# A change to a kernel

A Trainium2 kernel in raw Bass. Each change is traced through the code before it is run; then its result is given, and at the end why.

## The inputs

From the reference program:

~~~python
kernel_name = 'mk_prb_d1_jaxref_r4_3da668'
~~~

The reference program's inputs, by name, type and shape:

~~~text
L0_attn_x: float32 [4, 1024, 256]
L0_attn_gamma: float32 [256]
L0_attn_W_qkv: float32 [256, 3072]
L0_attn_W_gates: float32 [256, 16]
L0_attn_b_gates: float32 [16]
L0_attn_W_out: float32 [1024, 256]
L0_ffn_wqkv: float32 [2, 256, 1536]
L0_ffn_q_scale: float32 [2, 64]
L0_ffn_k_scale: float32 [2, 64]
L0_ffn_wo: float32 [2, 512, 256]
L0_ffn_ln_g: float32 [2, 256]
L0_ffn_ln_b: float32 [2, 256]
L0_ffn_w1: float32 [2, 256, 1364]
L0_ffn_b1: float32 [2, 1364]
L0_ffn_w2: float32 [2, 682, 256]
L0_ffn_b2: float32 [2, 256]
~~~

## The kernel

This version passes the check below. Parts that the changes do not touch are left out, as marked.

~~~python
from contextlib import ExitStack
import numpy as np
from concourse import mybir
F32 = mybir.dt.float32
F32R = mybir.dt.float32r
ALU = mybir.AluOpType
ACT = mybir.ActivationFunctionType
AXIS = mybir.AxisListType
P = 128
D = 256
CT = D // P
DH = 64
SEQ = 1024
BATCH = 4
TILES = 4
CHUNK = TILES * P
HALVES = SEQ // CHUNK
CHUNKS = BATCH * HALVES
PAIRS = 4
GROUP = 2 * PAIRS
GC = GROUP * DH
UNITS = 2 * PAIRS
HI, LO = 0, 1
PASSES = ((HI, HI), (HI, LO), (LO, HI))
MASKED = -1e30
VALUE, ZERO, VALUE_2 = range(3)
A_HEADS, A_WINDOW = 16, 64
A_GROUPS = A_HEADS // GROUP
A_INNER = A_HEADS * DH
def numbered(steps, sizes):
    first, n = {}, 0
    for step in steps:
        if step[0] in sizes:
# ... lines 34 to 36 left out
class Count:
    def __init__(self, sem, before, steps, sizes, unit=1, credit=0):
        self.sem, self.unit, self.credit = sem, unit, credit
        self.first0, self.before = numbered(before, sizes)
        self.first, self.each = numbered(steps, sizes)
    def number(self, it, step, i=0):
        return (self.first0 if it is None else self.first)[step] + i
    def past(self, it, step, i=0):
        return self.upto(it, self.number(it, step, i))
    def upto(self, it, n):
        if it is None:
            return self.credit + self.unit * (n + 1)
        return it * (self.unit * self.each) + (self.credit + self.unit * (self.before + n + 1))
def fill_steps(steps, sizes):
    return [(step, i) for step in steps if step[0] in sizes for i in range(sizes[step[0]])]
def key_tiles(half):
    for kt in range(-1 if half else 0, TILES):
# ... lines 54 to 73 stand in the diff
        minus_half = sb("minus_half", [P, TILES])
        x_tok = sb("x_tok", [P, TILES, D])
        xT = sb("xT", [P, 2, CT, CHUNK], F32R)
        q = sb("q", [P, A_GROUPS, PAIRS, CHUNK])
        o = sb("o", [P, A_GROUPS, 2, PAIRS, CHUNK], F32R)
        kT = sb("kT", [P, PAIRS, A_WINDOW + CHUNK])
# ... lines 80 to 87 stand in the diff
        mean_var = sb("mean_var", [P, TILES, 2])
        rstd = sb("rstd", [P, TILES])
        sumsq = sb("sumsq", [P, TILES])
# ... lines 91 to 144 stand in the diff
        hi_taken = count("hi_taken", highs)
        emptied = count("emptied", {kind: n for kind, n in fills.items() if kind not in wholes})
        copied = count("copied", wholes, credit=1)
        fills_before, fills_in = fill_steps(before, fills), fill_steps(steps, fills)
        def vacated(it, n):
            step, i = (fills_before if it is None else fills_in)[n]
            taken = copied if step[0] in wholes else emptied
            return taken.sem, taken.past(it, step, i)
# ... lines 153 to 159 stand in the diff
        o_emptied = count("o_emptied", {"values": 1}, credit=1)
        x_loaded = count("x_loaded", {"load_x": 1}, unit=16)
        bn_done = count("bn_done", {"norm_stats": 1})
        aggregated = count("aggregated", {"norm_stats": 1})
# ... lines 164 to 176 left out
        keys_back = count("keys_back", {"keys_back": 1}, unit=16, credit=1)
        y_loaded = count("y_loaded", {"load_y": 1}, unit=16)
        y_stored = count("y_stored", {"load_y": 1}, unit=16, credit=1)
        consts_loaded = nc.alloc_semaphore("a_consts_loaded")
# ... lines 181 to 187 stand in the diff
        zeroed = nc.alloc_semaphore("a_zeroed")
        CONSTS = 4
        pieces = []
# ... lines 191 to 201 left out
                return stages[i % 3][:, 0:shape[1]]
            return stages[i % 3][:, 0:shape[1] * shape[2]].rearrange("p (c n) -> p c n", n=shape[2])
        def prepared(it, h):
# ... lines 205 to 212 stand in the diff
            col = (2 * pair + head) * DH
            return values_of(half, group, tile)[:, col:col + DH]
        def like(source, place):
            if len(place.shape) == 2:
                return source[:]
            return source[:].rearrange("p (a b d) -> p a b d", a=place.shape[1], b=place.shape[2])
        block = ctx.enter_context(nc.Block())
# ... lines 220 to 226 stand in the diff
                sp.sem_inc(each.sem, 1)
            def load_x(it, h):
                if it is not None:
                    sp.wait_ge(filled.sem, filled.past(it, ("transpose_x", h - 1), CT - 1) if h else filled.upto(it, -1))
                sequence, half = prepared(it, h)
                sp.dma_start(x_tok[:], tokens_of(x, sequence, half)).then_inc(x_loaded.sem, 16)
            def store_normed(it, h):
                sp.wait_ge(x_normed.sem, x_normed.past(it, ("norm_apply", h)))
                sequence, half = prepared(it, h)
                sp.dma_start(tokens_of(normed, sequence, half, ahead=1), x_tok[:]).then_inc(normed_stored.sem, 16)
# ... lines 237 to 247 left out
            with sp.Fori(0, BATCH) as it:
                for step in steps:
# ... lines 250 to 254 left out
                    elif kind == "load_y":
                        sp.wait_ge(y_stored.sem, y_stored.upto(it, a - 1))
                        sp.sem_inc(sp_carried, 1)
                        sp.dma_start(y_tok[:], tokens_of(x, it, a)).then_inc(y_loaded.sem, 16)
                    elif kind == "keep_keys":
                        sp.wait_ge(copied.sem, copied.past(it, ("project_qk", a), 1) if a >= PAIRS else copied.upto(it, -1))
                        sp.sem_inc(sp_carried, 1)
                        sp.wait_ge(keys_kept.sem, keys_kept.upto(it, keys_kept.number(it, step) - 1))
# ... lines 263 to 274 stand in the diff
        @block.gpsimd
        def _(pool):
# ... lines 277 to 282 stand in the diff
            def rms_power(it, h):
                pool.wait_ge(ms_ready.sem, ms_ready.past(it, ("rms_scale", h)))
                nc.gpsimd.tensor_tensor(rms[:], rms[:], minus_half[:], ALU.pow).then_inc(rms_ready.sem, 1)
# ... lines 286 to 294 stand in the diff
                        power(it, a)
# ... lines 296 to 312 stand in the diff
        def _(pe):
            def take_bank(it, n):
                if n >= 3:
                    pe.wait_ge(*vacated(it, n - 3))
                elif it is not None:
                    pe.wait_ge(emptied.sem, emptied.upto(it, -1))
                    pe.wait_ge(copied.sem, copied.upto(it, -1))
                return bank[n % 3]
            def products(out, lhs, rhs, tiles):
                order = [(c, a, b) for c in range(tiles) for a, b in PASSES]
                for i, (c, a, b) in enumerate(order):
                    last = nc.tensor.matmul(out, lhs(c, a), rhs(c, b), start=(i == 0), stop=(i == len(order) - 1))
                return last
            def transpose_x(it, h):
                pe.wait_ge(x_ready.sem, x_ready.past(it, ("rms_apply", h)))
# ... lines 328 to 332 left out
            def gates(it, h):
# ... lines 334 to 339 left out
            def project_qk(it, a):
                k, pair = divmod(a, PAIRS)
                _, group = half_group(k)
                if k % A_GROUPS == 0 and pair == 0:
                    pe.wait_ge(emptied.sem, emptied.past(it, ("transpose_x", k // A_GROUPS - 1), CT - 1))
                for which in (0, 1):
                    out = take_bank(it, filled.number(it, ("project_qk", a), which))
                    col = which * A_INNER + (group * PAIRS + pair) * P
                    products(out[:], lambda c, part: wqkv[:, part, c, col:col + P], lambda c, part: xT[:, part, c, :],
                             CT).then_inc(filled.sem, 1)
            pe.wait_ge(consts_loaded, 16 * CONSTS)
            transpose_x(None, HALVES - 1)
            pe.wait_ge(stage_emptied, 5)
# ... lines 353 to 355 left out
            pe.wait_ge(stage_emptied, len(pieces))
            pe.wait_ge(zeroed, 1)
            with pe.Fori(0, BATCH) as it:
                for kind, a in steps:
# ... lines 360 to 413 stand in the diff
                        gates(it, a)
        def high_targets(it, kind, a):
            assert kind == "transpose_x"
            return [(lambda part, c=c: xT[:, part, c, :]) for c in range(CT)]
        def whole_targets(kind, a):
            if kind == "project_qk":
                k, pair = divmod(a, PAIRS)
# ... lines 421 to 430 stand in the diff
            act.sem_inc(copied.sem, 1)
            def take_high(it, kind, a):
                for i, place in enumerate(high_targets(it, kind, a)):
                    n = filled.number(it, (kind, a), i)
                    act.wait_ge(filled.sem, filled.upto(it, n))
                    nc.scalar.activation(place(HI), like(bank[n % 3], place(HI)), ACT.Copy).then_inc(hi_taken.sem, 1)
            def take_whole(it, kind, a):
                for i, place in enumerate(whole_targets(kind, a)):
# ... lines 439 to 444 stand in the diff
                    if it is not None or t:
                        act.wait_ge(squared.sem, squared.upto(it, squared.number(it, ("rms_sum", h), t) - 1))
                    nc.scalar.activation(square[:], x_tok[:, t, :], ACT.Square, accum_out=sumsq[:, t:t + 1]).then_inc(squared.sem, 1)
            def gates(it, h):
                act.wait_ge(gate_biased.sem, gate_biased.past(it, ("gates", h)))
                nc.scalar.activation(gate_in[:], gate_in[:], ACT.Exp, scale=-1.0).then_inc(gate_exped.sem, 1)
            for kind, a in before:
                if kind == "split":
                    act.wait_ge(staged[a % 3], 16 * (a // 3 + 1))
                    nc.scalar.activation(pieces[a][1], stage_of(a), ACT.Copy).then_inc(stage_hi_taken, 1)
# ... lines 455 to 462 left out
            with act.Fori(0, BATCH) as it:
                for kind, a in steps:
                    if kind == "project_qk" and PAIRS <= a < PAIRS * (A_GROUPS + 1):
# ... lines 466 to 478 stand in the diff
                    elif kind == "values":
                        _, group = half_group(a // PAIRS)
                        act.wait_ge(o_filled.sem, o_filled.past(it, (kind, a)))
                        nc.scalar.activation(o[:, group, HI, a % PAIRS, :], o_bank[:], ACT.Copy).then_inc(o_hi_taken.sem, 1)
# ... lines 483 to 487 left out
        def _(dve):
# ... lines 489 to 494 left out
            def norm_stats(it, h):
                dve.wait_ge(x_loaded.sem, x_loaded.past(it, ("load_x", h)))
# ... lines 497 to 499 left out
                dve.wait_ge(bn_done.sem, bn_done.past(it, ("norm_stats", h)))
# ... lines 501 to 504 left out
                dve.wait_ge(aggregated.sem, aggregated.past(it, ("norm_stats", h)))
                nc.vector.tensor_scalar(rstd[:], mean_var[:, :, 1], 1e-5, None, ALU.add).then_inc(var_ready.sem, 1)
            def norm_apply(it, h):
                dve.wait_ge(rstd_ready.sem, rstd_ready.past(it, ("norm_stats", h)))
# ... lines 509 to 512 left out
                dve.wait_ge(squared.sem, squared.past(it, ("rms_sum", h), TILES - 1))
                nc.vector.tensor_scalar(rms[:], sumsq[:], 1e-24, 1.0 / D, ALU.max, ALU.mult).then_inc(ms_ready.sem, 1)
            def rms_apply(it, h):
                dve.wait_ge(rms_ready.sem, rms_ready.past(it, ("rms_scale", h)))
                dve.wait_ge(normed_stored.sem, normed_stored.past(it, ("norm_apply", h)))
# ... lines 518 to 527 left out
                dve.wait_ge(gate_exped.sem, gate_exped.past(it, ("gates", h)))
                nc.vector.tensor_scalar(gate_in[:], gate_in[:], 1.0, None, ALU.add).then_inc(gate_plus_1.sem, 1)
                dve.wait_ge(gate_plus_1.sem, gate_plus_1.past(it, ("gates", h)))
# ... lines 531 to 533 left out
            for kind, a in before:
                if kind == "split":
                    _, hi, lo = pieces[a]
                    dve.wait_ge(stage_hi_taken, a + 1)
                    nc.vector.tensor_tensor(lo, stage_of(a), hi.bitcast(F32), ALU.subtract).then_inc(stage_emptied, 1)
                elif kind == "rms_apply":
                    dve.wait_ge(consts_loaded, 16 * CONSTS)
# ... lines 541 to 543 left out
                elif kind in highs:
                    take_low(None, kind, a)
# ... lines 546 to 580 stand in the diff
                        norm_apply(it, a)
                    elif kind == "rms_scale":
                        rms_scale(it, a)
# ... lines 584 to 587 left out
F_HEADS, F_WINDOW, F_DEPTH = 8, 128, 2
F_INNER = F_HEADS * DH
HID = D * 4 * 2 // 3
FH = 6
HT = -(-HID // FH)
# ... lines 593 to 596 left out
def ffn_phase(nc, layer, state_in, state_out, ahead_out, attended, wqkv_in, q_scale, k_scale, wo_in, ln_g, ln_b, w1_in, b1, w2_in, b2,
              masks, identity, tables_in):
    with ExitStack() as ctx:
        def sb(name, shape, dt=F32):
            return ctx.enter_context(nc.sbuf_tensor(f"f{layer}_{name}", shape, dt))
        NU = HALVES * UNITS
        wqkv = sb("wqkv", [P, 2, CT, 3 * F_INNER], F32R)
# ... lines 604 to 611 left out
        ident = sb("ident", [P, P])
        mask = sb("mask", [P, 2, 2 * P])
# ... lines 614 to 620 left out
        kT = sb("kT", [P, PAIRS, P + CHUNK])
        v = sb("v", [P, TILES, F_INNER])
        v_kept = sb("v_kept", [P, F_INNER])
        probT = sb("probT", [P, 2, 2 * TILES * P])
        u = sb("u", [P, 4, 2, CHUNK], F32R)
        prob = sb("prob", [P, 2, 2, 2, 2 * P])
# ... lines 627 to 635 left out
        neg_max = sb("neg_max", [P, 2, 2, 2])
        row_sum = sb("row_sum", [P, 2, 2, 2])
        row_inv = sb("row_inv", [P, 2, 2, 2])
        halves = prob[:].rearrange("p a b c d -> p (a b c d)").rearrange("p (s n) -> p s n", s=2)
        stages = [halves[:, 0], halves[:, 1], x1[:].rearrange("p t d -> p (t d)")]
        scores = [[ctx.enter_context(nc.psum_tensor(f"f{layer}_scores{i}{h}", [P, 2, 2 * P], F32)) for h in (0, 1)] for i in (0, 1)]
        bank = [ctx.enter_context(nc.psum_tensor(f"f{layer}_bank{i}", [P, 512], F32)) for i in range(3)]
        o_bank = ctx.enter_context(nc.psum_tensor(f"f{layer}_o_bank", [P, CHUNK], F32))
        y_banks = scores[1]
        steps = []
# ... lines 646 to 674 left out
        before = [("load_x", e), ("load_tables", e), ("split", 0), ("transpose_x", e), ("split", 1), ("split", 2), ("split", 3),
                  ("scale_tables", e), ("project_qk", t0), ("project_qk", t0 + 1), ("rope", t0), ("split", 4), ("project_qk", t0 + 2),
                  ("rope_sum", t0), ("rope", t0 + 1), ("split", 5), ("project_qk", t0 + 3), ("rope_sum", t0 + 1), ("rope", t0 + 2),
                  ("split", 6), ("transpose_qk", t0), ("project_v", e), ("rope_sum", t0 + 2), ("rope", t0 + 3), ("split", 7),
                  ("transpose_qk", t0 + 1), ("rope_sum", t0 + 3), ("split", 8), ("transpose_qk", t0 + 2), ("split", 9),
                  ("transpose_qk", t0 + 3), ("split", 10), ("split", 11)]
        def sem(name):
            return nc.alloc_semaphore(f"f{layer}_{name}")
        def count(name, sizes, unit=1, credit=0):
            return Count(sem(name), before, steps, sizes, unit, credit)
        fills = {"project_qk": 2, "project_v": TILES, "project_o": TILES, "transpose": 2, "transpose_x": CT, "transpose_h": CT,
                 "transpose_qk": 2, "up": 2}
        wholes = {kind: fills[kind] for kind in ("project_v", "transpose", "transpose_qk")}
        highs = {kind: n for kind, n in fills.items() if kind not in ("project_qk", "project_o", "up", *wholes)}
        filled = count("filled", fills)
        hi_taken = count("hi_taken", highs)
        emptied = count("emptied", {kind: n for kind, n in fills.items() if kind not in wholes})
        copied = count("copied", wholes, credit=1)
# ... lines 693 to 697 left out
        scored = count("scored", {"scores": 1})
        negated = count("negated", {"scores": 2})
        exped = count("exped", {"scores": 2}, credit=1)
        inverted = count("inverted", {"weigh": 1})
# ... lines 702 to 704 left out
        o_emptied = count("o_emptied", {"values": 1}, credit=1)
# ... lines 706 to 736 left out
        consts_loaded = sem("consts_loaded")
        staged = [sem(f"staged{i}") for i in range(3)]
        stage_hi_taken = sem("stage_hi_taken")
        stage_emptied = sem("stage_emptied")
        dve_carried, sp_carried, pool_carried = sem("dve_carried"), sem("sp_carried"), sem("pool_carried")
        zeroed = sem("zeroed")
        pieces = []
# ... lines 744 to 762 left out
        def values_of(half, tile):
            return v_kept[:] if tile < 0 or (half == 0 and tile == TILES - 1) else v[:, tile]
        def value_operand(half, tile, pair, head):
            col = (2 * pair + head) * DH
            return values_of(half, tile)[:, col:col + DH]
# ... lines 768 to 845 left out
                        sp.wait_ge(scored.sem, scored.past(it, ("scores", (a + 1) * UNITS - 1)))
# ... lines 847 to 882 left out
                pool.wait_ge(clamped.sem, clamped.past(it, ("project_qk", a)))
# ... lines 884 to 931 left out
            def take_bank(it, n):
                if n >= 3:
                    pe.wait_ge(*vacated(it, n - 3))
                elif it is not None:
                    pe.wait_ge(emptied.sem, emptied.upto(it, -1))
                    pe.wait_ge(copied.sem, copied.upto(it, -1))
                return bank[n % 3]
            def products(out, lhs, rhs, tiles):
                order = [(c, a, b) for c in range(tiles) for a, b in PASSES]
                for i, (c, a, b) in enumerate(order):
                    last = nc.tensor.matmul(out, lhs(c, a), rhs(c, b), start=(i == 0), stop=(i == len(order) - 1))
                return last
# ... lines 944 to 951 left out
                    pe.wait_ge(x_loaded.sem, x_loaded.past(it, ("load_x", a)))
# ... lines 953 to 992 left out
                        pe.wait_ge(exped.sem, exped.past(it, ("scores", a - 2), 1) if a >= 2 else exped.upto(it, -1))
# ... lines 994 to 1003 left out
                            pe.wait_ge(normalized.sem, normalized.past(it, ("weigh", a), head))
# ... lines 1005 to 1020 left out
                        pe.wait_ge(o_emptied.sem, o_emptied.past(it, ("values", PAIRS * (a + 1) - 1)))
# ... lines 1022 to 1041 left out
                            pe.wait_ge(exped.sem, exped.past(it, ("scores", (a // FH + 1) * UNITS - 1), 1))
# ... lines 1043 to 1072 left out
                        act.wait_ge(emptied.sem, emptied.past(it, ("project_qk", a - 1), which))
# ... lines 1074 to 1098 left out
                            act.wait_ge(negated.sem, negated.past(it, ("scores", a), head))
# ... lines 1100 to 1129 left out
                    dve.wait_ge(raw_taken.sem, raw_taken.past(it, ("project_qk", a), which))
                    nc.vector.tensor_reduce(norm[:, a % TILES, which, :], square[:, which, :].rearrange("p (h d) -> p h d", d=DH), AXIS.X,
                                            ALU.add).then_inc(emptied.sem, 1)
                dve.wait_ge(emptied.sem, emptied.past(it, ("project_qk", a), KEY))
# ... lines 1134 to 1145 left out
                dve.wait_ge(norm_ready.sem, norm_ready.past(it, ("project_qk", a)))
# ... lines 1147 to 1180 left out
                        dve.wait_ge(exped.sem, exped.past(it, ("scores", a), 1))
# ... lines 1182 to 1244 left out
def local_attention_program(nc, x, gamma, w_qkv, w_gates, b_gates, w_out, wqkv, q_scale, k_scale, wo, ln_g, ln_b, w1, b1, w2, b2,
# ... lines 1246 to 1248 left out
    attended = nc.dram_tensor("attended", [BATCH, SEQ, D], F32).ap()
# ... lines 1250 to 1253 left out
def window_masks(window):
    query, key = np.arange(P)[:, None], np.arange(2 * P)[None]
    distance = P + query - key
# ... lines 1257 to 1262 stand in the diff
    inv_freq = f(1) / f(10000) ** (half_idx / f(DH))
    t = np.arange(SEQ, dtype=f)
    freqs = t[:, None] * inv_freq[None, :]
    base = (half_idx + f(0.4 * DH)) / f(1.4 * DH)
    scale = base[None, :] ** ((t - SEQ // 2) / f(F_WINDOW // 2))[:, None]
    freqs, scale = (np.concatenate([a, a], axis=-1) for a in (freqs, scale))
# ... lines 1269 to 1272 left out
def kernel(L0_attn_x, L0_attn_gamma, L0_attn_W_qkv, L0_attn_W_gates, L0_attn_b_gates, L0_attn_W_out, L0_ffn_wqkv, L0_ffn_q_scale,
           L0_ffn_k_scale, L0_ffn_wo, L0_ffn_ln_g, L0_ffn_ln_b, L0_ffn_w1, L0_ffn_b1, L0_ffn_w2, L0_ffn_b2):
    import concourse.bacc as bacc
    from concourse.bass_utils import run_bass_kernel_spmd
    arrays = {
# ... lines 1278 to 1284 stand in the diff
    args = [nc.dram_tensor(name, a.shape, mybir.dt.from_np(a.dtype), kind="ExternalInput").ap() for name, a in arrays.items()]
    out = nc.dram_tensor("out", (BATCH, SEQ, D), F32, kind="ExternalOutput").ap()
    local_attention_program(nc, *args, out)
    return run_bass_kernel_spmd(nc, [arrays], core_ids=[0]).results[0]["out"]
~~~

## The check

Each version is built for the chip and then run in the instruction-level simulator with its race detector on. The run must end, and the outputs must be finite and agree with the reference within bounds. A version can fail by a data race, a semaphore race, a deadlock, NaN or inf, wrong values, a read of memory that it has not written, or a refusal by the build. The simulator fills memory that was never written with NaN and refuses most reads of bytes that still belong to an earlier tile.

## Change 1, to the kernel above

~~~diff
--- before.py
+++ after.py
@@ -54,20 +54,42 @@
         yield kt, max(2 * kt + 1, 0) * P, min(2 * kt + 3, 2 * TILES) * P, max(kt, 0) * P, min(kt + 2, TILES) * P
 def tokens_of(state, sequence, half, ahead=0):
     return state[sequence, ahead + half * CHUNK:ahead + (half + 1) * CHUNK, :].rearrange("(t p) d -> p t d", p=P)
+A_ORDER = [("scores", 0), ("softmax", 0), ("weigh", 0), ("keep_keys", 0), ("scores", 1), ("transpose", 0), ("softmax", 1), ("weigh", 1),
+           ("keep_keys", 1), ("project_v", 0), ("project_v", 1), ("project_v", 2), ("project_v", 3), ("load_x", 0), ("scores", 2), ("values", 0),
+           ("transpose", 1), ("softmax", 2), ("weigh", 2), ("keep_keys", 2), ("norm_stats", 0), ("norm_apply", 0), ("scores", 3), ("load_y", 0),
+           ("project_qk", 4), ("values", 1), ("transpose", 2), ("softmax", 3), ("weigh", 3), ("keep_keys", 3), ("rms_sum", 0), ("rms_scale", 0),
+           ("scores", 4), ("project_qk", 5), ("values", 2), ("transpose", 3), ("softmax", 4), ("weigh", 4), ("keep_keys", 4), ("keys_back", 8),
+           ("rms_apply", 0), ("scores", 5), ("project_qk", 6), ("values", 3), ("transpose", 4), ("softmax", 5), ("weigh", 5), ("keep_keys", 5),
+           ("keys_back", 9), ("project_v", 4), ("project_v", 5), ("project_v", 6), ("project_v", 7), ("scores", 6), ("values", 4),
+           ("project_qk", 7), ("project_out", 0), ("project_out", 1), ("project_out", 2), ("project_out", 3), ("transpose", 5), ("softmax", 6),
+           ("weigh", 6), ("keep_keys", 6), ("keys_back", 10), ("transpose_x", 0), ("gates", 0), ("scores", 7), ("project_qk", 8), ("values", 5),
+           ("transpose", 6), ("softmax", 7), ("weigh", 7), ("keep_keys", 7), ("keys_back", 11), ("scores", 8), ("project_qk", 9), ("values", 6),
+           ("transpose", 7), ("softmax", 8), ("weigh", 8), ("keys_back", 12), ("scores", 9), ("project_qk", 10), ("values", 7), ("transpose", 8),
+           ("softmax", 9), ("weigh", 9), ("keys_back", 13), ("project_v", 8), ("project_v", 9), ("project_v", 10), ("project_v", 11),
+           ("load_x", 1), ("scores", 10), ("values", 8), ("project_qk", 11), ("project_out", 4), ("project_out", 5), ("project_out", 6),
+           ("project_out", 7), ("transpose", 9), ("softmax", 10), ("weigh", 10), ("keys_back", 14), ("norm_stats", 1), ("norm_apply", 1),
+           ("scores", 11), ("load_y", 1), ("project_qk", 12), ("values", 9), ("transpose", 10), ("softmax", 11), ("weigh", 11),
+           ("keys_back", 15), ("rms_sum", 1), ("rms_scale", 1), ("scores", 12), ("project_qk", 13), ("values", 10), ("transpose", 11),
+           ("softmax", 12), ("weigh", 12), ("rms_apply", 1), ("scores", 13), ("project_qk", 14), ("values", 11), ("transpose", 12),
+           ("softmax", 13), ("weigh", 13), ("project_v", 12), ("project_v", 13), ("project_v", 14), ("project_v", 15), ("scores", 14),
+           ("values", 12), ("project_qk", 15), ("project_out", 8), ("project_out", 9), ("project_out", 10), ("project_out", 11),
+           ("transpose", 13), ("softmax", 14), ("weigh", 14), ("transpose_x", 1), ("gates", 1), ("scores", 15), ("project_qk", 16),
+           ("values", 13), ("transpose", 14), ("softmax", 15), ("weigh", 15), ("project_qk", 17), ("values", 14), ("transpose", 15),
+           ("project_qk", 18), ("values", 15), ("project_qk", 19), ("project_out", 12), ("project_out", 13), ("project_out", 14),
+           ("project_out", 15)]
 def attention_phase(nc, x, gamma, w_qkv, w_gates, b_gates, w_out, masks, identity, normed, hidden, attended):
     with ExitStack() as ctx:
         def sb(name, shape, dt=F32):
             return ctx.enter_context(nc.sbuf_tensor("a_" + name, shape, dt))
         BLOCKS = HALVES * A_GROUPS
-        NU = BLOCKS * UNITS
-        NP = BLOCKS * PAIRS
-        K0 = P - A_WINDOW
-        KEYS = A_WINDOW + P
+        BLOCK = A_WINDOW
+        SLOT = 3 * BLOCK
+        PROBS = TILES * SLOT + BLOCK
         wqkv = sb("wqkv", [P, 2, CT, 3 * A_INNER], F32R)
         wout = sb("wout", [P, 2, A_INNER // P, D], F32R)
         wgate = sb("wgate", [P, 2, CT, A_HEADS], F32R)
         ident = sb("ident", [P, P])
-        mask = sb("mask", [P, 2, KEYS])
+        mask = sb("mask", [P, 2, P])
         gamma_row = sb("gamma_row", [P, D])
         bgate_row = sb("bgate_row", [P, A_HEADS])
         zero_rows = sb("zero_rows", [BATCH, D])
@@ -80,8 +102,8 @@
         k_kept = sb("k_kept", [P, A_GROUPS, PAIRS, A_WINDOW])
         v = sb("v", [P, TILES, GC])
         v_kept = sb("v_kept", [P, A_GROUPS, GC])
-        probT = sb("probT", [P, 2, 2 * TILES * P])
-        prob = sb("prob", [P, 2, 2, 2, 2 * P])
+        probT = sb("probT", [P, 2, 2, PROBS])
+        prob = sb("prob", [P, 2, 2, TILES, P])
         y_tok = sb("y_tok", [P, TILES, D])
         square = sb("square", [P, D], mybir.dt.bfloat16)
         bn = sb("bn", [P, TILES, 6])
@@ -91,54 +113,22 @@
         rms = sb("rms", [P, TILES])
         gate_in = sb("gate_in", [P, TILES, A_HEADS])
         gate = sb("gate", [P, HALVES, TILES, A_HEADS])
-        neg_max = sb("neg_max", [P, 2, 2, 2])
-        row_sum = sb("row_sum", [P, 2, 2, 2])
-        row_inv = sb("row_inv", [P, 2, 2, 2])
+        neg_max = sb("neg_max", [P, 2, 2, TILES])
+        row_sum = sb("row_sum", [P, 2, 2, TILES])
+        row_inv = sb("row_inv", [P, 2, 2, TILES])
         halves = prob[:].rearrange("p a b c d -> p (a b c d)").rearrange("p (s n) -> p s n", s=2)
         stages = [halves[:, 0], halves[:, 1], y_tok[:].rearrange("p t d -> p (t d)")]
-        scores = [[ctx.enter_context(nc.psum_tensor(f"a_scores{i}{h}", [P, 2, 2 * P], F32)) for h in (0, 1)] for i in (0, 1)]
+        scores = [[ctx.enter_context(nc.psum_tensor(f"a_scores{i}{h}", [P, TILES, P], F32)) for h in (0, 1)] for i in (0, 1)]
         bank = [ctx.enter_context(nc.psum_tensor(f"a_bank{i}", [P, 512], F32)) for i in range(3)]
         o_bank = ctx.enter_context(nc.psum_tensor("a_o_bank", [P, CHUNK], F32))
-        prepare = {2: "load_x", 4: "norm_stats", 5: "norm_apply", 6: "rms_sum", 7: "rms_scale", 9: "rms_apply",
-                   12: "transpose_x", 13: "gates"}
-        steps = []
-        for s in range(NU + 3):
-            k, r = divmod(s, UNITS)
-            if s < NU:
-                steps.append(("scores", s))
-            if s % (2 * UNITS) == 6 and s < NU:
-                steps.append(("load_y", s // (2 * UNITS)))
-            if r == 6:
-                steps.append(("project_qk", PAIRS * (k + 1)))
-            elif r in (0, 2) and k >= 1:
-                steps.append(("project_qk", PAIRS * k + 1 + r // 2))
-            if r == 4 and k >= 1:
-                steps.append(("project_out", k - 1))
-            if s >= 4 and s % 2 == 0:
-                steps.append(("values", (s - 4) // 2))
-            if r == 4 and k >= 1:
-                steps.append(("project_qk", PAIRS * k + 3))
-            if 2 <= s < NU + 2:
-                steps.append(("transpose", s - 2))
-            if s < NU:
-                steps += [("softmax", s), ("weigh", s)]
-            if r % 2 == 1 and k < A_GROUPS:
-                steps.append(("keep_keys", s // 2))
-            if r % 2 == 1 and A_GROUPS - 1 <= k < BLOCKS - 1:
-                steps.append(("keys_back", PAIRS * (k + 1) + r // 2))
-            if r == 2 and k < BLOCKS:
-                steps.append(("project_v", k))
-            for h in range(HALVES):
-                if s - 2 * UNITS * h in prepare:
-                    steps.append((prepare[s - 2 * UNITS * h], h))
-        steps += [("project_qk", PAIRS * BLOCKS + 3), ("project_out", BLOCKS - 1)]
+        steps = list(A_ORDER)
         e, a0 = HALVES - 1, PAIRS * BLOCKS
         before = [("load_x", e), ("norm_stats", e), ("norm_apply", e), ("rms_sum", e), ("rms_scale", e), ("split", 0), ("rms_apply", e),
                   ("split", 1), ("transpose_x", e), ("split", 2), ("split", 3), ("split", 4), ("gates", e), ("project_qk", a0), ("split", 5),
                   ("project_qk", a0 + 1), ("split", 6), ("project_qk", a0 + 2), ("split", 7), ("project_qk", a0 + 3), ("split", 8)]
         def count(name, sizes, unit=1, credit=0):
             return Count(nc.alloc_semaphore("a_" + name), before, steps, sizes, unit, credit)
-        fills = {"project_qk": 2, "project_v": TILES, "project_out": TILES, "transpose": 2, "transpose_x": CT, "gates": 1}
+        fills = {"project_qk": 2, "project_v": 1, "project_out": 1, "transpose": 2, "transpose_x": CT, "gates": 1}
         wholes = {kind: fills[kind] for kind in ("project_qk", "project_v", "transpose")}
         highs = {kind: n for kind, n in fills.items() if kind not in ("project_out", "gates", *wholes)}
         filled = count("filled", fills)
@@ -153,7 +143,7 @@
         scored = count("scored", {"scores": 1})
         negated = count("negated", {"scores": 2})
         exped = count("exped", {"scores": 2}, credit=1)
-        inverted = count("inverted", {"weigh": 1})
+        inverted = count("inverted", {"weigh": 2})
         normalized = count("normalized", {"weigh": 2})
         o_filled = count("o_filled", {"values": 1})
         o_hi_taken = count("o_hi_taken", {"values": 1})
@@ -181,7 +171,7 @@
         staged = [nc.alloc_semaphore(f"a_staged{i}") for i in range(3)]
         stage_hi_taken = nc.alloc_semaphore("a_stage_hi_taken")
         stage_emptied = nc.alloc_semaphore("a_stage_emptied")
-        dve_carried, sp_carried, pool_carried = (nc.alloc_semaphore(f"a_{name}_carried") for name in ("dve", "sp", "pool"))
+        dve_carried, sp_carried, pool_carried, pe_carried = (nc.alloc_semaphore(f"a_{name}_carried") for name in ("dve", "sp", "pool", "pe"))
         zero_rows_ready = nc.alloc_semaphore("a_zero_rows_ready")
         zero_rows_stored = nc.alloc_semaphore("a_zero_rows_stored")
         exponent_ready = nc.alloc_semaphore("a_exponent_ready")
@@ -205,8 +195,12 @@
             return 0 if it is None else (it + (h + 1) // HALVES) % BATCH, (h + 1) % HALVES
         def half_group(k):
             return (k // A_GROUPS) % HALVES, k % A_GROUPS
-        def unit_place(u):
-            return u // UNITS, u % UNITS // 2, 2 * (u % 2)
+        def blocks_of(row):
+            return row.rearrange("p (t s c) -> p t s c", t=TILES, c=BLOCK)
+        def lower_probs(head, turn):
+            return blocks_of(probT[0:BLOCK, turn, head, BLOCK:PROBS])[:, :, 0:2, :]
+        def upper_probs(head, turn):
+            return blocks_of(probT[BLOCK:P, turn, head, 0:PROBS - BLOCK])[:, :, 0:3:2, :]
         def values_of(half, group, tile):
             return v_kept[:, group] if tile < 0 or (half == 0 and tile == TILES - 1) else v[:, tile]
         def value_operand(half, group, tile, pair, head):
@@ -220,7 +214,7 @@
         @block.sync
         def _(sp):
             sp.dma_start(ident[:], identity).then_inc(consts_loaded, 16)
-            sp.dma_start(mask[:], masks.rearrange("s p k -> p s k")[:, :, K0:2 * P]).then_inc(consts_loaded, 16)
+            sp.dma_start(mask[:], masks.rearrange("s p k -> p s k")).then_inc(consts_loaded, 16)
             sp.dma_start(gamma_row[:], gamma.unsqueeze(0).broadcast_to([P, D])).then_inc(consts_loaded, 16)
             sp.dma_start(bgate_row[:], b_gates.unsqueeze(0).broadcast_to([P, A_HEADS])).then_inc(consts_loaded, 16)
             for each in (y_stored, keys_kept, keys_back):
@@ -263,12 +257,12 @@
                         sp.dma_start(k_kept[:, a // PAIRS, a % PAIRS, :], kT[:, a % PAIRS, CHUNK:CHUNK + A_WINDOW]).then_inc(keys_kept.sem, 16)
                     elif kind == "keys_back":
                         k, pair = divmod(a, PAIRS)
-                        sp.wait_ge(scored.sem, scored.past(it, ("scores", UNITS * (k - 1) + 2 * pair + 1)))
+                        sp.wait_ge(scored.sem, scored.past(it, ("scores", PAIRS * (k - 1) + pair)))
                         sp.wait_ge(keys_back.sem, keys_back.upto(it, keys_back.number(it, step) - 1))
                         sp.dma_start(kT[:, pair, 0:A_WINDOW], k_kept[:, k % A_GROUPS, pair, :]).then_inc(keys_back.sem, 16)
-                    elif kind == "project_out" and a % A_GROUPS == A_GROUPS - 1:
-                        sp.wait_ge(emptied.sem, emptied.past(it, step, TILES - 1))
-                        sp.dma_start(tokens_of(attended, it, a // A_GROUPS), y_tok[:]).then_inc(y_stored.sem, 16)
+                    elif kind == "project_out" and a // TILES % A_GROUPS == A_GROUPS - 1 and a % TILES == TILES - 1:
+                        sp.wait_ge(emptied.sem, emptied.past(it, step))
+                        sp.dma_start(tokens_of(attended, it, a // (A_GROUPS * TILES)), y_tok[:]).then_inc(y_stored.sem, 16)
             sp.wait_ge(y_stored.sem, y_stored.upto(BATCH, -1))
             sp.wait_ge(normed_stored.sem, normed_stored.upto(BATCH, -1))
             sp.wait_ge(zero_rows_stored, 16 * 2)
@@ -277,6 +271,8 @@
             pool.memset(zero_rows[:], 0.0).then_inc(zero_rows_ready, 1)
             pool.memset(minus_half[:], -0.5).then_inc(exponent_ready, 1)
             pool.memset(kT[:, :, 0:A_WINDOW], 0.0)
+            pool.memset(v_kept[:], 0.0)
+            pool.memset(probT[:], 0.0).then_inc(zeroed, 1)
             def power(it, h):
                 pool.wait_ge(var_ready.sem, var_ready.past(it, ("norm_stats", h)))
                 nc.gpsimd.tensor_tensor(rstd[:], rstd[:], minus_half[:], ALU.pow).then_inc(rstd_ready.sem, 1)
@@ -286,9 +282,6 @@
             pool.wait_ge(exponent_ready, 1)
             power(None, HALVES - 1)
             rms_power(None, HALVES - 1)
-            pool.wait_ge(stage_emptied, len(pieces))
-            pool.memset(prob[:, :, :, :, 0:K0], 0.0).then_inc(zeroed, 1)
-            pool.wait_ge(zeroed, 1)
             with pool.Fori(0, BATCH) as it:
                 for kind, a in steps:
                     if kind == "norm_stats":
@@ -296,17 +289,17 @@
                     elif kind == "rms_scale":
                         rms_power(it, a)
                     elif kind == "weigh":
-                        k, pair, tile = unit_place(a)
+                        k, pair = divmod(a, PAIRS)
                         half, group = half_group(k)
-                        if a % (2 * UNITS) == 0:
+                        if a % (A_GROUPS * PAIRS) == 0:
                             pool.wait_ge(gated.sem, gated.upto(it, half - 1))
-                        pool.wait_ge(inverted.sem, inverted.past(it, (kind, a)))
-                        pool.sem_inc(pool_carried, 1)
                         for head in (0, 1):
                             h = group * GROUP + 2 * pair + head
-                            for t in (0, 1):
-                                part = prob[:, a % 2, head, t, K0:2 * P]
-                                last = nc.gpsimd.tensor_scalar(part, part, row_inv[:, a % 2, head, t:t + 1], gate[:, half, tile + t, h:h + 1],
+                            pool.wait_ge(inverted.sem, inverted.past(it, (kind, a), head))
+                            pool.sem_inc(pool_carried, 1)
+                            for t in range(TILES):
+                                part = prob[:, a % 2, head, t, :]
+                                last = nc.gpsimd.tensor_scalar(part, part, row_inv[:, a % 2, head, t:t + 1], gate[:, half, t, h:h + 1],
                                                                ALU.mult, ALU.mult)
                             last.then_inc(normalized.sem, 1)
         @block.tensor
@@ -360,54 +353,61 @@
                     if kind == "project_qk":
                         project_qk(it, a)
                     elif kind == "scores":
-                        k, pair, tile = unit_place(a)
+                        k, pair = divmod(a, PAIRS)
                         half, group = half_group(k)
-                        if tile == 0:
-                            pe.wait_ge(copied.sem, copied.past(it, ("project_qk", PAIRS * k + pair), 1) if k else copied.upto(it, -1))
-                            if half:
-                                pe.wait_ge(keys_back.sem, keys_back.past(it, ("keys_back", PAIRS * k + pair)))
+                        pe.wait_ge(copied.sem, copied.past(it, ("project_qk", PAIRS * k + pair), 1) if k else copied.upto(it, -1))
+                        if half:
+                            pe.wait_ge(keys_back.sem, keys_back.past(it, ("keys_back", PAIRS * k + pair)))
                         pe.wait_ge(exped.sem, exped.past(it, ("scores", a - 2), 1) if a >= 2 else exped.upto(it, -1))
-                        for t in (0, 1):
-                            col = (tile + t) * P
-                            for head in (0, 1):
-                                rows = slice(DH * head, DH * (head + 1))
-                                mm = nc.tensor.matmul(scores[a % 2][head][:, t, K0:2 * P], q[rows, group, pair, col:col + P],
-                                                      kT[rows, pair, col:col + KEYS], start=True, stop=True)
+                        pe.sem_inc(pe_carried, 1)
+                        for t in range(TILES):
+                            for b in (0, 1):
+                                col = t * P + b * BLOCK
+                                for head in (0, 1):
+                                    rows = slice(DH * head, DH * (head + 1))
+                                    keys = kT[rows, pair, col:col + P].rearrange("p (s c) -> p s c", c=BLOCK)
+                                    out = scores[a % 2][head][b * BLOCK:(b + 1) * BLOCK, t, :].rearrange("p (s c) -> p s c", c=BLOCK)
+                                    mm = nc.tensor.matmul(out, q[rows, group, pair, col:col + BLOCK], keys if b else keys[:, ::-1, :],
+                                                          start=True, stop=True)
                         mm.then_inc(scored.sem, 1)
                     elif kind == "transpose":
                         for head in (0, 1):
                             out = take_bank(it, filled.number(it, (kind, a), head))
                             pe.wait_ge(normalized.sem, normalized.past(it, ("weigh", a), head))
-                            for j in range(4):
-                                last = nc.tensor.transpose(out[:, j * P:(j + 1) * P], prob[:, a % 2, head, j // 2, (j % 2) * P:(j % 2 + 1) * P],
-                                                           ident[:])
+                            for t in range(TILES):
+                                last = nc.tensor.transpose(out[:, t * P:(t + 1) * P], prob[:, a % 2, head, t, :], ident[:])
                             last.then_inc(filled.sem, 1)
                     elif kind == "values":
                         k, pair = divmod(a, PAIRS)
                         half, group = half_group(k)
-                        pe.wait_ge(copied.sem, copied.past(it, ("transpose", 2 * a + 1), 1))
+                        if pair == 0:
+                            pe.wait_ge(copied.sem, copied.past(it, ("project_v", TILES * k + TILES - 1)))
+                        pe.wait_ge(copied.sem, copied.past(it, ("transpose", a), 1))
                         pe.wait_ge(o_emptied.sem, o_emptied.upto(it, a - 1))
-                        order = list(key_tiles(half))
-                        for i, (tile, p0, p1, o0, o1) in enumerate(order):
+                        order = [(t, BLOCK + t * SLOT, t * P, min(SLOT, CHUNK - t * P)) for t in range(TILES)]
+                        if half:
+                            order = [(-1, 0, 0, BLOCK)] + order
+                        for i, (tile, p0, o0, n) in enumerate(order):
                             for head in (0, 1):
-                                mm = nc.tensor.matmul(o_bank[DH * head:DH * (head + 1), o0:o1], value_operand(half, group, tile, pair, head),
-                                                      probT[:, head, p0:p1], start=(i == 0), stop=(i == len(order) - 1),
+                                mm = nc.tensor.matmul(o_bank[DH * head:DH * (head + 1), o0:o0 + n], value_operand(half, group, tile, pair, head),
+                                                      probT[:, a % 2, head, p0:p0 + n], start=(i == 0), stop=(i == len(order) - 1),
                                                       skip_group_check=True)
                         mm.then_inc(o_filled.sem, 1)
                     elif kind == "project_v":
-                        _, group = half_group(a)
-                        for t in range(TILES):
-                            out = take_bank(it, filled.number(it, (kind, a), t))
-                            col = 2 * A_INNER + group * GC
-                            products(out[:], lambda c, part: xT[:, part, c, t * P:(t + 1) * P], lambda c, part: wqkv[:, part, c, col:col + GC],
-                                     CT).then_inc(filled.sem, 1)
+                        k, t = divmod(a, TILES)
+                        _, group = half_group(k)
+                        out = take_bank(it, filled.number(it, (kind, a)))
+                        col = 2 * A_INNER + group * GC
+                        products(out[:], lambda c, part: xT[:, part, c, t * P:(t + 1) * P], lambda c, part: wqkv[:, part, c, col:col + GC],
+                                 CT).then_inc(filled.sem, 1)
                     elif kind == "project_out":
-                        _, group = half_group(a)
-                        pe.wait_ge(o_emptied.sem, o_emptied.past(it, ("values", PAIRS * (a + 1) - 1)))
-                        for t in range(TILES):
-                            out = take_bank(it, filled.number(it, (kind, a), t))
-                            products(out[:, 0:D], lambda c, part: o[:, group, part, c, t * P:(t + 1) * P],
-                                     lambda c, part: wout[:, part, group * PAIRS + c, :], PAIRS).then_inc(filled.sem, 1)
+                        k, t = divmod(a, TILES)
+                        _, group = half_group(k)
+                        if t == 0:
+                            pe.wait_ge(o_emptied.sem, o_emptied.past(it, ("values", PAIRS * (k + 1) - 1)))
+                        out = take_bank(it, filled.number(it, (kind, a)))
+                        products(out[:, 0:D], lambda c, part: o[:, group, part, c, t * P:(t + 1) * P],
+                                 lambda c, part: wout[:, part, group * PAIRS + c, :], PAIRS).then_inc(filled.sem, 1)
                     elif kind == "transpose_x":
                         transpose_x(it, a)
                     elif kind == "gates":
@@ -421,10 +421,8 @@
                 _, group = half_group(k)
                 return [q[:, group, pair, :], kT[:, pair, A_WINDOW:A_WINDOW + CHUNK]]
             if kind == "project_v":
-                half, group = half_group(a)
-                return [values_of(half, group, t) for t in range(TILES)]
-            assert kind == "transpose"
-            return [probT[:, head, a % 2 * 4 * P:(a % 2 + 1) * 4 * P] for head in (0, 1)]
+                k, t = divmod(a, TILES)
+                return [values_of(*half_group(k), t)]
         @block.scalar
         def _(act):
             act.sem_inc(exped.sem, 1)
@@ -439,6 +437,12 @@
                     n = filled.number(it, (kind, a), i)
                     act.wait_ge(filled.sem, filled.upto(it, n))
                     nc.scalar.activation(place, bank[n % 3][:], ACT.Copy).then_inc(copied.sem, 1)
+            def take_probs(it, a):
+                for head in (0, 1):
+                    n = filled.number(it, ("transpose", a), head)
+                    act.wait_ge(filled.sem, filled.upto(it, n))
+                    nc.scalar.activation(lower_probs(head, a % 2), blocks_of(bank[n % 3][0:BLOCK]), ACT.Copy)
+                    nc.scalar.activation(upper_probs(head, a % 2), blocks_of(bank[n % 3][BLOCK:P]), ACT.Copy).then_inc(copied.sem, 1)
             def rms_sum(it, h):
                 act.wait_ge(x_normed.sem, x_normed.past(it, ("norm_apply", h)))
                 for t in range(TILES):
@@ -466,13 +470,15 @@
                         act.wait_ge(keys_kept.sem, keys_kept.past(it, ("keep_keys", a - PAIRS)))
                     if kind in highs:
                         take_high(it, kind, a)
+                    elif kind == "transpose":
+                        take_probs(it, a)
                     elif kind in wholes:
                         take_whole(it, kind, a)
                     elif kind == "softmax":
                         for head in (0, 1):
                             act.wait_ge(negated.sem, negated.past(it, ("scores", a), head))
-                            for t in (0, 1):
-                                e = nc.scalar.activation(prob[:, a % 2, head, t, K0:2 * P], scores[a % 2][head][:, t, K0:2 * P], ACT.Exp,
+                            for t in range(TILES):
+                                e = nc.scalar.activation(prob[:, a % 2, head, t, :], scores[a % 2][head][:, t, :], ACT.Exp,
                                                          bias=neg_max[:, a % 2, head, t:t + 1], scale=-1.0,
                                                          accum_out=row_sum[:, a % 2, head, t:t + 1])
                             e.then_inc(exped.sem, 1)
@@ -546,35 +552,35 @@
             with dve.Fori(0, BATCH) as it:
                 for kind, a in steps:
                     if kind == "scores":
-                        k, _, tile = unit_place(a)
-                        half, _ = half_group(k)
+                        half, _ = half_group(a // PAIRS)
                         dve.wait_ge(scored.sem, scored.past(it, (kind, a)))
                         dve.sem_inc(dve_carried, 1)
                         for head in (0, 1):
-                            for t in (0, 1):
-                                s = scores[a % 2][head][:, t, K0:2 * P]
-                                m = nc.vector.tensor_tensor_reduce(out=s, in0=s, in1=mask[:, min(half * TILES + tile + t, 1)], scale=-DH ** -0.5,
+                            for t in range(TILES):
+                                s = scores[a % 2][head][:, t, :]
+                                m = nc.vector.tensor_tensor_reduce(out=s, in0=s, in1=mask[:, min(half * TILES + t, 1)], scale=-DH ** -0.5,
                                                                    scalar=3e38, op0=ALU.add, op1=ALU.min,
                                                                    accum_out=neg_max[:, a % 2, head, t:t + 1])
                             m.then_inc(negated.sem, 1)
                     elif kind in highs:
                         take_low(it, kind, a)
                     elif kind == "weigh":
-                        dve.wait_ge(exped.sem, exped.past(it, ("scores", a), 1))
-                        nc.vector.reciprocal(row_inv[:, a % 2], row_sum[:, a % 2]).then_inc(inverted.sem, 1)
+                        for head in (0, 1):
+                            dve.wait_ge(exped.sem, exped.past(it, ("scores", a), head))
+                            nc.vector.reciprocal(row_inv[:, a % 2, head], row_sum[:, a % 2, head]).then_inc(inverted.sem, 1)
                     elif kind == "values":
                         _, group = half_group(a // PAIRS)
                         dve.wait_ge(o_hi_taken.sem, o_hi_taken.past(it, (kind, a)))
                         nc.vector.tensor_tensor(o[:, group, LO, a % PAIRS, :], o_bank[:], o[:, group, HI, a % PAIRS, :].bitcast(F32),
                                                 ALU.subtract).then_inc(o_emptied.sem, 1)
                     elif kind == "project_out":
-                        half, group = half_group(a)
-                        if group == 0:
+                        k, t = divmod(a, TILES)
+                        half, group = half_group(k)
+                        if group == 0 and t == 0:
                             dve.wait_ge(y_loaded.sem, y_loaded.past(it, ("load_y", half)))
-                        for t in range(TILES):
-                            n = filled.number(it, (kind, a), t)
-                            dve.wait_ge(filled.sem, filled.upto(it, n))
-                            nc.vector.tensor_tensor(y_tok[:, t, :], bank[n % 3][:, 0:D], y_tok[:, t, :], ALU.add).then_inc(emptied.sem, 1)
+                        n = filled.number(it, (kind, a))
+                        dve.wait_ge(filled.sem, filled.upto(it, n))
+                        nc.vector.tensor_tensor(y_tok[:, t, :], bank[n % 3][:, 0:D], y_tok[:, t, :], ALU.add).then_inc(emptied.sem, 1)
                     elif kind == "norm_stats":
                         norm_stats(it, a)
                     elif kind == "norm_apply":
@@ -1257,6 +1263,13 @@
     other = np.where((distance >= 0) & (distance <= window), 0.0, MASKED)
     first = np.where(key < P, MASKED, other)
     return np.stack([first, other]).astype(np.float32)
+def block_masks():
+    query, key = np.arange(P)[:, None], np.arange(P)[None]
+    place = np.where(query < A_WINDOW, (key + A_WINDOW) % P, key)
+    distance = A_WINDOW + query % A_WINDOW - place
+    other = np.where((distance >= 0) & (distance <= A_WINDOW), 0.0, MASKED)
+    first = np.where((query < A_WINDOW) & (place < A_WINDOW), MASKED, other)
+    return np.stack([first, other]).astype(np.float32)
 def rotary_tables():
     f = np.float32
     half_idx = np.arange(0, DH, 2, dtype=f)
@@ -1278,7 +1291,7 @@
         "x": L0_attn_x, "gamma": L0_attn_gamma, "w_qkv": L0_attn_W_qkv, "w_gates": L0_attn_W_gates, "b_gates": L0_attn_b_gates,
         "w_out": L0_attn_W_out, "wqkv": L0_ffn_wqkv, "q_scale": L0_ffn_q_scale, "k_scale": L0_ffn_k_scale, "wo": L0_ffn_wo,
         "ln_g": L0_ffn_ln_g, "ln_b": L0_ffn_ln_b, "w1": L0_ffn_w1, "b1": L0_ffn_b1, "w2": L0_ffn_w2, "b2": L0_ffn_b2,
-        "gated_masks": window_masks(A_WINDOW), "layer_masks": window_masks(F_WINDOW), "identity": np.eye(P, dtype=np.float32),
+        "gated_masks": block_masks(), "layer_masks": window_masks(F_WINDOW), "identity": np.eye(P, dtype=np.float32),
         "tables": rotary_tables()}
     arrays = {f"in_{name}": np.ascontiguousarray(a) for name, a in arrays.items()}
     nc = bacc.Bacc("TRN2", target_bir_lowering=False, num_devices=1)
~~~

### Trace

1. Hunks in order.
 - `A_ORDER` replaces the generated `steps`, and `BLOCK`=64, `SLOT`=192, `PROBS`=832 appear.
 - `mask` is [P,2,128]. `probT` is [P,2,2,832]. `prob` is [P,2,2,4,128]. The statistics hold four tiles, and each `scores` tensor is [P,4,128].
 - `project_v` and `project_out` fill one bank per step. `inverted` counts 2 per weigh, and `pe_carried` is new.
 - `lower_probs` and `upper_probs` are new. The mask DMA takes whole rows, and `keys_back` and the y store are re-indexed.
 - Pool zeroes `v_kept` and `probT` early. The wait on `stage_emptied` and the `prob` memset go.
 - PE scores, transposes, values and projections are rewritten, with matching ACT and DVE loops and `block_masks`.

2. Space. `probT` grows from 8192 to 13312 bytes per partition, `mask` shrinks by 512, and the three statistics grow by 96. The large tensors are wqkv 49152, o 32768, wout 16384, q 16384, probT 13312, kT 9216, and xT, v and prob 8192 each. With the remainder the sum is about 182000 bytes, against roughly 208 KiB usable. PSUM is four scores banks of 2 KiB, three `bank` and one `o_bank`: eight exactly.

3. Do the score columns match the keys? `kT` index i is position i-64. For t=3, b=1, col=448 and the slice ends at 576, the width of `kT`. Query r of a block needs slice places r..r+64, at most 127. For b=0, `keys[:, ::-1, :]` puts the current block in columns 0:64 and the previous one in 64:128. `place = (key + A_WINDOW) % P` says the same for query<64. For b=1 both are unswapped. The first mask removes place<64 only for queries of block 0, whose previous block does not exist. Every row keeps its own key, so no row sum is empty.

4. Are the score matmuls legal? Head 0 uses rows 0:64 and head 1 rows 64:128, which are different row tiles. The Trainium skill's PSUM page calls two row tiles in one bank and quadrant a collision. Here the heads write `scores[a % 2][0]` and `[1]`, separate banks. The b halves share a bank on different partitions. All have start=True and accumulate nothing. Stationary is 64x64, moving 128 columns, with a step of -64. The printed lines show no obstacle to a negative step; the builder's slicing of `::-1` cannot be checked here.

5. Are the probabilities placed correctly? After the transpose, rows 0:64 hold block 2t for both query blocks. Rows 64:128 hold block 2t-1 for the first query block and 2t+1 for the second. Lower writes go to 64+192t, blocks 0 and 1. Upper writes go to 192t and 192t+128. For t=1, 192 equals 64+128, block 2 of slot 0: key block 1 against query block 2. 320 is slot 1 block 1. The last upper run ends at 3*192+192=768, inside the slice. Lower block 2, upper block 0 and lower 0:64 are never written afterwards and stay zero from the memset.

6. Accumulation in `o_bank`. Half 0 covers columns 0:192, 128:320, 256:448, 384:512. The first clears the bank's bits for its two quadrants, later ones add on overlaps and overwrite clear columns. Half 1 starts with 0:64 from `v_kept`, then the same four. Heads sit in different quadrants. All 512 columns are covered.

7. Does the early memset race? `pool.memset(probT[:], 0.0).then_inc(zeroed, 1)` precedes `pe.wait_ge(zeroed, 1)`. ACT writes `probT` or `v_kept` only after `filled` from loop matmuls behind that wait. Each Q7 core does its share in order, so completion of the last memset covers the two before. The removed Pool waits protected `prob` against the staging pieces; the first `prob` write now follows a score, behind PE's `stage_emptied` wait. Piece 8 stages through `y_tok`; SP passes `norm_apply` 0, a DVE loop event after split 8, before `load_y` 0.

8. Double buffers. For a=2, PE order is transpose 0, then scores 2. `scored` 2 thus implies the reads of `prob[0]` are done before softmax 2 writes. `values` 0 precedes `transpose` 2, so `take_probs` 2 cannot overwrite live data. At a=6, transpose 4 and values 4 both precede their overwriters. Across iterations transpose 14 and values 14 precede scores 0 and transpose 0. `neg_max` is guarded by `exped.past(... a - 2, 1)`.

9. Weigh halves. DVE increments `inverted` per head after `exped` of that head, and Pool waits for that head. `row_inv` of turn a%2 was read by Pool at a-2, and transpose a-2 waited for both `normalized` counts before scores a. Gates: a=0 waits upto -1, a=8 waits for gates 0, which stands before scores 7.

10. Keys. `project_qk` 4 writes `kT[0]` after scores 0 and waits for keep_keys 0. `keys_back` 8 waits scored 4, which through copied qk 4 implies keep_keys 0 landed. `keys_back` 12 waits scored 8, implying keep_keys 4. `project_qk` 19 follows scores 15. No order is left open.

11. Values and xT. `project_v` 4..7 stand after values 3 and before values 4; `filled` implies values 3 finished, and values 4 waits `copied` of project_v 7. That wait is needed, since transpose 4 precedes project_v 4. `v_kept` for half 0 tile 3 survives to values 8..15. `transpose_x` 0 follows qk 7 and project_v 7; `transpose_x` 1 follows qk 15 and project_v 15.

12. Outputs. `project_out` 0 follows values 3; `project_out` 3 precedes values 8, which rewrites `o[0]`. The y store fires at a=7 and 15, halves 0 and 1, and `load_y` 1 comes after 7. DVE waits for y at a=0 and 8. Banks are taken by `filled.number` with one per step, released through `vacated`.

13. Deadlock. All engines walk one list, and the waits traced point to earlier steps in it: Pool's norm_stats 0 follows weigh 2, for which DVE has already produced `inverted`; each transpose follows its weigh. The list holds scores, softmax, weigh, transpose and values 0..15, qk 4..19, project_v and project_out 0..15.

14. Operands. ACT copies run on 64 partitions starting at 0 or 64, three free dimensions, fp32 from PSUM to SBUF. Pool touches SBUF only. DVE reads one PSUM tensor and one SBUF mask.

15. Weighing. No fault was found. The riskiest access is the upper half of `probT` at block offsets 0 and 2, closed by `upper_probs` agreeing with `BLOCK + t * SLOT`. The remaining doubt is the reversed slice and unseen lines. The forecast is that the version should pass.

Verdict before the run: it passes the check (chance of passing: 86 in 100).

### Result

The version passed the check.

## Why change 1 passed

A near version failed with a data race:

~~~text
RaceCondition: Single-core race (core 0)
READ(a_v) without proper synchronization with prior op WRITE(a_v) which is Activation instruction #46, but this READ is only synchronized with Activation instructions through #45.
Prior Instruction I-2409 : ACT Activation wait:S[a_filled]>=R[Activation_tmp_2406] out=[dt.float32@a_v_set+512:[[2048, 128], [1, 512]]] in=[dt.float32@a_bank0_set:[[512, 128], [1, 512]], 0, 1, 0] func=ActivationFunctionType.Copy  update:S[a_copied]++1
[cut]
~~~

From that version to this one:

~~~diff
--- before.py
+++ after.py
@@ -381,4 +381,6 @@
                         k, pair = divmod(a, PAIRS)
                         half, group = half_group(k)
+                        if pair == 0:
+                            pe.wait_ge(copied.sem, copied.past(it, ("project_v", TILES * k + TILES - 1)))
                         pe.wait_ge(copied.sem, copied.past(it, ("transpose", a), 1))
                         pe.wait_ge(o_emptied.sem, o_emptied.upto(it, a - 1))
~~~

The easiest break was the read of `v` by `values` with pair 0. Its other ACT wait, `copied.past(it, ("transpose", a), 1)`, covers only copies up to that transpose. `A_ORDER` puts transposes 0, 4, 8 and 12 before `project_v` 0, 4, 8 and 12, so the four V copies of the block come later in the `copied` count. The added wait for `("project_v", TILES * k + TILES - 1)` covers them. Pairs 1 to 3 wait for transposes that follow the copies.

The near version lacks exactly this wait. Its message names an ACT write at `a_v_set+512`, 512 columns, which is `v[:, 1]`, and sync only through #45. The fit is close: `project_v` 3 takes the bank that `project_v` 0 filled, so `take_bank` already waits for tile 0's copy, and tile 1's is the first uncovered. Block 0 as the place is likely, since the message gives no step.

In the kernel before the change, `values` 0 waited for transpose 1, which was generated after `project_v` 0, so the transpose wait covered V too. The rule comes from the code's counting semaphore and the message: a wait covers only increments up to its number.

The trace in hindsight. The forecast was right. Step 11 decided it: "That wait is needed, since transpose 4 precedes project_v 4", and the near run bears it out. Step 15 ranked the `probT` offsets as riskier and left this wait unnamed. Step 7 takes SP's stop at `norm_apply` 0 from a branch in left-out lines, and step 13's single list for all engines rests partly on them. The pass settles the doubt about `keys[:, ::-1, :]` for build and simulator; a chip was not run.

To carry over. When a step list is reordered and one counting semaphore serves several kinds of copy, check for each reader that the awaited number lies after every copy it reads, not only after the kind it names.
